# A change to a kernel

A Trainium2 kernel in raw Bass. Each change is traced through the code before it is run; then its result is given, and at the end why.

## The inputs

From the reference program:

~~~python
kernel_name = 'mk_cond_resid_d1_seqx_r4_586c96'
~~~

The reference program's inputs, by name, type and shape:

~~~text
x: float32 [128, 64, 1024]
cond_512: float32 [128, 128]
L0_cond_weights: float32 [4, 64, 64, 3]
L0_cond_biases: float32 [4, 64]
L0_cond_mod_w: float32 [4, 64, 128]
L0_cond_mod_b: float32 [4, 64]
~~~

## The kernel

This version passes the check below. Parts that the changes do not touch are left out, as marked.

~~~python
from contextlib import ExitStack
import concourse.bass as bass
from concourse import mybir
ALU = mybir.AluOpType
ACT = mybir.ActivationFunctionType
F32 = mybir.dt.float32
F32R = mybir.dt.float32r
B = 128
C = 64
NG = 4
NGR = B // NG
NC = NG * C
Q = 2
NQ = B // Q
L2 = 512
XW = L2 + 4
EC = 32
XR = 4
XH = 3
TR = 3
NP = 4
ND = 2
EPS = 1e-8 * (C * 9)
PROLOGUE = [(0, 0), (0, 1), (0, 2), (0, 3), (1, 0), (1, 1), (0, 4), (0, 5), (0, 6)]
FIRST = [[(1, 2), (1, 3)], [(1, 4), (1, 5), (1, 6)], [(2, 0), (2, 1)], [(2, 2), (2, 3)]]
SLOTS = [[(1, 4), (1, 5), (1, 6)], [(2, 0), (2, 1)], [(2, 2)], [(2, 3)]]
def units_of(b):
    g, i = divmod(b, NG)
    return [(g + d, u) for d, u in (SLOTS if g else FIRST)[i] if g + d < NGR]
ORDER = PROLOGUE + [x for b in range(B) for x in units_of(b)]
PLACE = {x: n for n, x in enumerate(ORDER)}
def build(nc, xin, xe, cw, a2, b1, q3, ed, wt, mwt, bb, st, eye, out):
    with ExitStack() as ctx:
        def sb(name, shape, dt=F32):
            return ctx.enter_context(nc.sbuf_tensor(name, shape, dt))
        def sem(name):
            return ctx.enter_context(nc.semaphore(name))
        X = sb("X", [128, XR, Q, XW])
        xh = sb("xh", [128, XH, Q, XW], F32R)
        xl = sb("xl", [128, XH, Q, XW], F32R)
        T = sb("T", [128, TR, Q, L2])
        Wf = sb("Wf", [128, 2, 5, 128])
        W = sb("W", [128, 2, 5, 2, 2, 2, 128], F32R)
        Gf = sb("Gf", [128, 2, 4, 128])
        Gh = sb("Gh", [128, 2, 4, 128], F32R)
        Gl = sb("Gl", [128, 2, 3, 128], F32R)
        Q2f = sb("Q2f", [128, 2, 3, 128])
        Q2h = sb("Q2h", [128, 2, 3, 128], F32R)
        Q2l = sb("Q2l", [128, 2, 2, 128], F32R)
        Q3f = sb("Q3f", [128, 2, 2, 128])
        Q3h = sb("Q3h", [128, 2, 2, 128], F32R)
        Q3l = sb("Q3l", [128, 2, 128], F32R)
        ID = sb("ID", [128, 2, 128])
# ... lines 54 to 62 left out
        E = sb("E", [128, 4, 3, 128])
        BB = sb("BB", [128, 2, 4])
        EYE = sb("EYE", [128, C])
        S = sb("S", [128, 4, B])
        AA = sb("AA", [128, 4, B])
        DD = sb("DD", [128, 4, B])
        RR = sb("RR", [128, 4, B])
# ... lines 70 to 77 left out
        cv = sb("cv", [128, B])
# ... lines 79 to 81 left out
        XE = sb("XE", [128, B, 9])
        EP = sb("EP", [128, B, 4])
        ZE = sb("ZE", [128, EC, 8])
        Y = sb("Y", [128, EC, 14])
        U = sb("U", [128, EC, 12])
        HH = sb("HH", [128, EC, 12])
        b1s = sb("b1s", [128, 14, C])
        Tw = T[0:64].rearrange("p s q k -> p (s q k)")
        WT = Tw[:, 0:768].rearrange("p (l t m) -> p l t m", l=4, t=3)
        SQ = Tw[:, 768:2304].rearrange("p (l t m) -> p l t m", l=4, t=3)
        flat = lambda t, a, e: t[:].rearrange("p a b -> p (a b)")[:, a:e]
        flat3 = lambda t, a, e: t[:].rearrange("p a v b -> p (a v b)")[:, a:e]
        MW = flat3(Gf, 0, 512).rearrange("p (l m) -> p l m", l=4)
        ST = flat3(Gf, 512, 512 + B)
        b1p = flat3(Wf, 0, 14 * C)
        b1w = flat(b1s, 0, 14 * C)
        XS = flat(b1s, 0, 9 * EC).rearrange("p (b n) -> p b n", n=9)
        XB = flat(b1s, 9 * EC, 18 * EC).rearrange("p (b n) -> p b n", n=9)
        Y1 = flat(AA, 0, 13 * EC).rearrange("p (b n) -> p b n", n=13)
        Y2 = flat(RR, 0, 12 * EC).rearrange("p (b n) -> p b n", n=12)
        def psum(name):
            return ctx.enter_context(nc.psum_tensor(name, [128, 512], F32))
        po = [psum("po0"), psum("po1")]
        pg = [psum(f"pg{i}") for i in range(NP)]
        pe_ = psum("pe")
        ps = psum("ps")
        s_in = {n: sem("i_" + n) for n in ("mwt", "st", "bb", "wt", "q3", "a2", "cw", "b1", "ed", "xe", "eye")}
        s_x = [sem(f"x{i}") for i in range(XR)]
        s_st = [sem(f"st{i}") for i in range(TR)]
        s_w = [sem("w0"), sem("w1")]
        s_xh, s_xl = sem("xh"), sem("xl")
        s_o, s_t, s_fin = sem("o"), sem("t"), sem("fin")
        s_c, s_ce = sem("c"), sem("ce")
        s_q3f, s_q3h, s_q3l = sem("q3f"), sem("q3h"), sem("q3l")
        s_q2h, s_q2l, s_gh, s_gl, s_wh, s_wl = (sem(n) for n in ("q2h", "q2l", "gh", "gl", "wh", "wl"))
        s_id = sem("id")
        s_e, s_ed = sem("e"), sem("ed")
        s_a2, s_cl, s_b1d = sem("a2l"), sem("cl"), sem("b1d")
        s_pp, s_ch, s_one, s_ms, s_sq, s_ss, s_sc, s_k0, s_b1, s_bs = (
            sem(n) for n in ("pp", "ch", "one", "ms", "sq", "ss", "sc", "k0", "b1", "bs"))
        SC_S, SC_SQ2, SC_A2, SC_D32, SC_A, SC_K1, SC_D, SC_K2, SC_K3, SC_CV = range(1, 11)
        K_A2, K_C, K_B1, K_B1D = 1, 2, 3, 4
        r32 = lambda ap: ap.bitcast(F32)
        def bc(ap, n):
            return ap.unsqueeze(2).to_broadcast([ap.shape[0], ap.shape[1], n])
        def bc2(ap, n):
            return ap.rearrange("p (a b) -> p a b", a=2).unsqueeze(2).to_broadcast([ap.shape[0], 2, n * C, 2])
        def split_mm(eng, o, wh_, wl_, rh, rl, first, last):
            eng.matmul(o, wh_, rh, start=first, stop=False)
            eng.matmul(o, wh_, rl, start=False, stop=False)
            return eng.matmul(o, wl_, rh, start=False, stop=last)
        def lone_mm(eng, o, wh_, wl_, r, first, last):
            eng.matmul(o, wh_, r, start=first, stop=False)
            return eng.matmul(o, wl_, r, start=False, stop=last)
        def lone_low(eng, h, f):
            return eng.tensor_tensor(h, f, r32(h), ALU.subtract)
        gs = lambda ap, g: ap[:, g * NG:(g + 1) * NG]
        bank = lambda ap, v: ap[:, 0:256 * v].rearrange("p (a v m) -> p a v m", a=2, v=v)
        cols = lambda ap: ap.rearrange("p a (m b) -> p a m b", b=2) if len(ap.shape) == 3 else ap.rearrange(
            "p a v (m b) -> p a (v m) b", b=2)
        cnt = lambda g, u: PLACE[g, u] + 1
        q3b = lambda: q3s[:].rearrange("p v o -> p (v o)").unsqueeze(2).to_broadcast([128, 2 * C, 2])
        q3d = lambda g, a: D32[:, g * NG + 2 * a:g * NG + 2 * a + 2].unsqueeze(1).to_broadcast([128, 2 * C, 2])
        edge_at = {}
        for k in range(4):
            edge_at[(0, k)] = (0, k)
        for c in range(1, B // EC):
            for k in range(4):
                edge_at[(EC // NG * c - 5 + k, 3)] = (c, k)
        lo, hi = slice(0, 64), slice(64, 128)
        block = ctx.enter_context(nc.Block())
        @block.sync
        def _(sp):
            for n, dst, src in (("mwt", MW, mwt.rearrange("p (l m) -> p l m", l=4)),
                                ("b1", b1w[:, 2 * C:6 * C], b1),
                                ("bb", BB[:], bb.rearrange("p (k l) -> p k l", k=2)),
                                ("q3", q3s[:], q3.rearrange("p (k o) -> p k o", k=2)),
                                ("eye", EYE[:], eye)):
                sp.dma_start(dst, src).then_inc(s_in[n], 16)
            def load(n):
                if n >= XR:
                    sp.wait_ge(s_xl, n - XR + 1)
                sp.dma_start(X[:, n % XR], xin[n * Q:(n + 1) * Q].rearrange("b p k -> p b k")
                             ).then_inc(s_x[n % XR], 16)
            def store(n):
                sp.wait_ge(s_fin, n + 1)
                sp.dma_start(out[n * Q:(n + 1) * Q].rearrange("b p k -> p b k"), T[:, n % TR]
                             ).then_inc(s_st[n % TR], 16)
            def cross(g, part):
                w = r32(W[:, g % 2])
                a, e = (0, 2) if part == 0 else (2, 5)
                f = min(e, 4)
                sp.wait_ge(s_wh, 2 * g + part + 1)
                sp.wait_ge(s_wl, 2 * g + part + 1)
                sp.dma_start(w[hi, a:e, :, :, 1], w[lo, a:e, :, :, 0]).then_inc(s_w[g % 2], 16)
                sp.dma_start(w[lo, a + 1:f + 1, :, :, 1], w[hi, a:f, :, :, 0]).then_inc(s_w[g % 2], 16)
            for n in range(XR):
                load(n)
            sp.dma_start(XE[:], xe).then_inc(s_in["xe"], 16)
            cross(0, 0)
            cross(0, 1)
            for g in range(NGR):
                n = NG // Q * g
                if n + XR < NQ:
                    load(n + XR)
                if n:
                    store(n - 1)
                if n + 1 + XR < NQ:
                    load(n + 1 + XR)
                if g + 1 < NGR:
                    cross(g + 1, 0)
                    cross(g + 1, 1)
                store(n)
            store(NQ - 1)
            for i in range(TR):
                sp.wait_ge(s_st[i], 16 * len(range(i, NQ, TR)))
        @block.tensor
        def _(pe):
            def conv(b):
                g, i = divmod(b, NG)
                n, q = divmod(b, Q)
                if i == 0:
                    pe.wait_ge(s_wh, 2 * g + 2)
                    pe.wait_ge(s_wl, 2 * g + 2)
                    pe.wait_ge(s_w[g % 2], 2 * 16 * ND * (g // 2 + 1))
                if q == 0:
                    pe.wait_ge(s_xh, n + 1)
                    pe.wait_ge(s_xl, n + 1)
                if b >= 2:
                    pe.wait_ge(s_t, b - 1)
                for j in range(5):
                    w = [W[:, g % 2, j, t, i // 2].rearrange("p r (o b) -> p (r o) b", b=2)[:, :, i % 2] for t in range(2)]
                    m = split_mm(pe, po[b % 2][:, :], w[0], w[1], xh[:, n % XH, q, j:j + L2], xl[:, n % XH, q, j:j + L2],
                                 j == 0, j == 4)
                m.then_inc(s_o, 1)
            def unit(g, u):
                n = PLACE[g, u]
                o = [bank(pg[n % NP], 1)[:, :, 0]] if u in (1, 6) else [bank(pg[n % NP], 2)[:, :, v] for v in range(2)]
                if n >= NP:
                    pe.wait_ge(s_ce, n - NP + 1)
                def a_(o, p, d, first, last):
                    w = [t[:, 256 * p + 128 * d:256 * p + 128 * d + 128] for t in (A2h, A2l)]
                    if p == 0:
                        return split_mm(pe, o, *w, Q3h[:, :, 0], Q3l[:], first, last)
                    return lone_mm(pe, o, *w, Q3h[:, :, 1], first, last)
                def b_(o, v, p, first, last):
                    if p < 2:
                        w = [t[:, 2 * v - p + 1].rearrange("p r i -> p (r i)") for t in (B1h, B1l)]
                        return split_mm(pe, o, *w, Q2h[:, :, p], Q2l[:, :, p], first, last)
                    w = [t[:, v - 1].rearrange("p r i -> p (r i)") for t in (B1dh, B1dl)]
                    return lone_mm(pe, o, *w, Q2h[:, :, 2], first, last)
                def c_(o, v, p, first, last):
                    d = v - p
                    if p < 3:
                        return split_mm(pe, o, Ch[:, d, :], Cl[:, d, :], Gh[:, :, p], Gl[:, :, p], first, last)
                    return lone_mm(pe, o, Ch[:, 2 + d, :], Cl[:, 2 + d, :], Gh[:, :, 3], first, last)
                if u == 0:
                    pe.wait_ge(s_q3h, g + 1)
                    pe.wait_ge(s_q3l, 2 * g + 2)
                    a_(o[0], 0, 0, True, True)
                    a_(o[1], 0, 1, True, False)
                    m = a_(o[1], 1, 0, False, True)
                elif u == 1:
                    m = a_(o[0], 1, 1, True, True)
                elif u == 2:
                    pe.wait_ge(s_q2h, 2 * g + 2)
                    pe.wait_ge(s_q2l, 2 * g + 2)
                    b_(o[0], 0, 0, True, False)
                    b_(o[0], 0, 1, False, True)
                    b_(o[1], 1, 0, True, False)
                    b_(o[1], 1, 1, False, False)
                    if g == 0:
                        pe.wait_ge(s_b1d, 1)
                    m = b_(o[1], 1, 2, False, True)
                elif u == 3:
                    b_(o[0], 2, 0, True, False)
                    b_(o[0], 2, 1, False, False)
                    b_(o[0], 2, 2, False, True)
                    m = b_(o[1], 3, 2, True, True)
                elif u == 4:
                    pe.wait_ge(s_gh, 2 * g + 1)
                    pe.wait_ge(s_gl, 3 * g + 1)
                    c_(o[0], 0, 0, True, True)
                    c_(o[1], 1, 0, True, False)
                    m = c_(o[1], 1, 1, False, True)
                elif u == 5:
                    pe.wait_ge(s_gh, 2 * g + 2)
                    pe.wait_ge(s_gl, 3 * g + 3)
                    c_(o[0], 2, 1, True, False)
                    c_(o[0], 2, 2, False, True)
                    c_(o[1], 3, 2, True, False)
                    m = c_(o[1], 3, 3, False, True)
                else:
                    m = c_(o[0], 4, 3, True, True)
                m.then_inc(s_c, 1)
            def edge(c, k):
                pe.wait_ge(s_ed, 5 * c + k + 1)
                if k == 0:
                    for t in range(3):
                        m = pe.matmul(pe_[:, 0:7 * EC], E[:, 0, t, :], XS[:, :, t:t + 7], start=t == 0, stop=t == 2)
                elif k == 1:
                    pe.matmul(pe_[:, 0:7 * EC], E[:, 1, 0, :], ZE[:, :, 1:8], start=True, stop=False)
                    pe.matmul(pe_[:, 0:7 * EC], E[:, 1, 2, :], ZE[:, :, 0:7], start=False, stop=True)
                    m = pe.matmul(pe_[:, 7 * EC:13 * EC], E[:, 1, 1, :], ZE[:, :, 1:7], start=True, stop=True)
                elif k == 2:
                    for t in range(3):
                        m = pe.matmul(pe_[:, 0:10 * EC], E[:, 2, t, :], U[:, :, t:t + 10], start=t == 0, stop=t == 2)
                else:
                    for t in range(3):
                        m = pe.matmul(pe_[:, 0:4 * EC], E[:, 3, t, :], XB[:, :, t:t + 7:2], start=t == 0, stop=t == 2)
                m.then_inc(s_e, 1)
# ... lines 293 to 297 left out
            def energy(l):
                o = pe_[:, 0:128] if l == 2 else ps[:, l * 128:l * 128 + 128]
                for t in range(3):
                    m = pe.matmul(o, SQ[:, l, t], tmp[0:64, l, :], start=t == 0, stop=t == 2)
                return m
# ... lines 303 to 329 left out
            for b in range(B):
                for x in units_of(b):
                    unit(*x)
                conv(b)
                if divmod(b, NG) in edge_at:
                    edge(*edge_at[divmod(b, NG)])
        @block.scalar
        def _(act):
            for n, dst, src in (("st", ST, st), ("wt", WT, wt.rearrange("p (l t m) -> p l t m", l=4, t=3)),
                                ("a2", A2f[:], a2), ("cw", Cf[:], cw.rearrange("p (d m) -> p d m", d=4)),
                                ("ed", E[:], ed.rearrange("p (l t m) -> p l t m", l=4, t=3))):
                act.dma_start(dst, src).then_inc(s_in[n], 16)
            def x_high(n):
                act.wait_ge(s_x[n % XR], 16 * (n // XR + 1))
                if n >= XH:
                    act.wait_ge(s_o, Q * (n - XH + 1))
                act.copy(xh[:, n % XH], X[:, n % XR]).then_inc(s_xh, 1)
            def t_out(b):
                n = b // Q
                act.wait_ge(s_o, b + 1)
                if b % Q == 0 and n >= TR:
                    act.wait_ge(s_st[n % TR], 16 * (n // TR))
                act.activation(T[:, n % TR, b % Q], po[b % 2][:, :], ACT.Identity,
                               bias=cv[:, b:b + 1], scale=DD[:, 3, b:b + 1]).then_inc(s_t, 1)
            def q3_high(g):
                act.wait_ge(s_q3f, g + 1)
                if g:
                    act.wait_ge(s_c, cnt(g - 1, 1))
                act.copy(Q3h[:], Q3f[:]).then_inc(s_q3h, 1)
            def high(g, u):
                act.wait_ge(s_ce, cnt(g, u))
                if u < 2:
                    v = slice(0, 2) if u == 0 else slice(2, 3)
                    if g:
                        act.wait_ge(s_c, cnt(g - 1, 3))
                    act.copy(Q2h[:, :, v], Q2f[:, :, v]).then_inc(s_q2h, 1)
                elif u < 4:
                    v = slice(0, 2) if u == 2 else slice(2, 4)
                    if g:
                        act.wait_ge(s_c, cnt(g - 1, 6))
                    act.copy(Gh[:, :, v], Gf[:, :, v]).then_inc(s_gh, 1)
                else:
                    v = slice(0, 2) if u == 4 else slice(2, 5)
                    if g >= 2:
                        act.wait_ge(s_o, NG * (g - 1))
                    act.copy(W[:, g % 2, v, 0, :, 0].rearrange("p v a m -> p a v m"), Wf[:, :, v]).then_inc(s_wh, 1)
            act.wait_ge(s_one, 1)
            act.activation(one[:], one[:], ACT.Sqrt)
# ... lines 378 to 381 left out
            act.wait_ge(s_in["a2"], 16)
            act.copy(A2h[:], A2f[:]).then_inc(s_k0, 1)
            for l in (0, 1):
                act.activation(pairs(l), twice(l), ACT.Square)
# ... lines 386 to 391 left out
            act.wait_ge(s_in["cw"], 16)
            act.copy(Ch[:], Cf[:]).then_inc(s_k0, 1)
            q3_high(0)
            act.wait_ge(s_sc, SC_A)
# ... lines 396 to 398 left out
            act.copy(B1h[:, :, 0, :], b1s[:, 0:11:2, :])
            act.copy(B1h[:, :, 1, :], b1s[:, 2:13:2, :]).then_inc(s_k0, 1)
            high(0, 0)
            high(0, 1)
            for r in range(2):
                p = slice(64 * r, 64 * r + 64)
                for h in range(2):
                    a = 2 + 2 * h + r
                    act.copy(B1dh[p, 0:2, h, :], b1s[p, a:a + 5:4, :])
                m = act.copy(B1dh[p, 2, :, :], b1s[p, 10 + r, :].unsqueeze(1).to_broadcast([64, 2, C]))
            m.then_inc(s_k0, 1)
            q3_high(1)
            x_high(0)
            high(0, 2)
            high(0, 3)
            high(1, 0)
            high(1, 1)
            high(0, 4)
            high(0, 6)
            x_high(1)
            q3_high(2)
            for b in range(B):
                g, i = divmod(b, NG)
                if b == 1:
                    act.wait_ge(s_sc, SC_CV)
                if b:
                    t_out(b - 1)
                if b % Q == 0 and b // Q + 2 < NQ:
                    x_high(b // Q + 2)
                for x in units_of(b):
                    if x[1] != 5:
                        high(*x)
                if i == 3 and g + 3 < NGR:
                    q3_high(g + 3)
            t_out(B - 1)
        @block.gpsimd
        def _(pool):
            pool.memset(one[:], 1.0).then_inc(s_one, 1)
            pool.memset(b1w[:, 0:2 * C], 0.0)
            pool.memset(b1w[:, 6 * C:14 * C], 0.0)
            pool.memset(b1p, 0.0).then_inc(s_ms, 1)
            for d in range(2):
                pool.memset(r32(W[lo, d, 0, :, :, 1]), 0.0)
            for t in (ZE, Y, U, HH):
                m = pool.memset(t[:], 0.0)
            m.then_inc(s_ms, 1)
            pool.wait_ge(s_ms, 2)
            def q3_full(g):
                if g:
                    pool.wait_ge(s_q3h, g)
                    pool.wait_ge(s_q3l, 2 * g)
                for a in range(2):
                    m = pool.tensor_tensor(Q3f[:, a].rearrange("p v (o b) -> p (v o) b", b=2), q3b(), q3d(g, a), ALU.mult)
                m.then_inc(s_q3f, 1)
            def q3_low(g):
                pool.wait_ge(s_q3h, g + 1)
                pool.tensor_tensor(Q3l[:], Q3f[:, :, 0], r32(Q3h[:, :, 0]), ALU.subtract).then_inc(s_q3l, 1)
                pool.wait_ge(s_q3l, 2 * g + 1)
                lone_low(pool, Q3h[hi, :, 1], Q3f[hi, :, 1]).then_inc(s_q3l, 1)
                pool.wait_ge(s_q3l, 2 * g + 2)
            def low(g, u):
                if u == 0:
                    pool.wait_ge(s_q2h, 2 * g + 1)
                    pool.tensor_tensor(Q2l[:], Q2f[:, :, 0:2], r32(Q2h[:, :, 0:2]), ALU.subtract).then_inc(s_q2l, 1)
                elif u == 1:
                    pool.wait_ge(s_q2h, 2 * g + 2)
                    pool.wait_ge(s_q2l, 2 * g + 1)
                    lone_low(pool, Q2h[hi, :, 2], Q2f[hi, :, 2]).then_inc(s_q2l, 1)
                    pool.wait_ge(s_q2l, 2 * g + 2)
                elif u == 2:
                    pool.wait_ge(s_gh, 2 * g + 1)
                    pool.tensor_tensor(Gl[:, :, 0:2], Gf[:, :, 0:2], r32(Gh[:, :, 0:2]), ALU.subtract).then_inc(s_gl, 1)
                elif u == 3:
                    pool.wait_ge(s_gh, 2 * g + 2)
                    pool.tensor_tensor(Gl[:, :, 2], Gf[:, :, 2], r32(Gh[:, :, 2]), ALU.subtract).then_inc(s_gl, 1)
                    pool.wait_ge(s_gl, 3 * g + 2)
                    lone_low(pool, Gh[hi, :, 3], Gf[hi, :, 3]).then_inc(s_gl, 1)
                    pool.wait_ge(s_gl, 3 * g + 3)
            def identity(g):
                if g:
                    pool.wait_ge(s_ce, cnt(g - 1, 5))
                pool.tensor_tensor(cols(ID[:]), EYE[:].unsqueeze(1).unsqueeze(3).to_broadcast([128, 2, C, 2]),
                                   bc2(gs(inv3, g), 1), ALU.mult).then_inc(s_id, 1)
            def finish(n):
                pool.wait_ge(s_t, Q * (n + 1))
                pool.wait_ge(s_ed, 5 * (n * Q // EC) + 5)
                e = T[:, n % TR, :, :]
                pool.tensor_copy(e[:, :, 0:2], EP[:, n * Q:(n + 1) * Q, 0:2])
                pool.tensor_copy(e[:, :, L2 - 2:L2], EP[:, n * Q:(n + 1) * Q, 2:4]).then_inc(s_fin, 1)
            pool.wait_ge(s_k0, K_B1)
            for h in range(2):
                m = pool.tensor_tensor(B1l[:, :, h, :], b1s[:, 2 * h:2 * h + 11:2, :], r32(B1h[:, :, h, :]), ALU.subtract)
            m.then_inc(s_b1, 1)
            q3_full(1)
            q3_low(1)
            pool.tensor_tensor(Cl[:], Cf[:], r32(Ch[:]), ALU.subtract).then_inc(s_cl, 1)
            pool.wait_ge(s_sc, SC_D)
            pool.wait_ge(s_in["eye"], 16)
            identity(0)
            low(1, 0)
            low(1, 1)
            q3_full(2)
            q3_low(2)
            for b in range(B):
                g, i = divmod(b, NG)
                if i == 0 and g + 1 < NGR:
                    identity(g + 1)
                for x in units_of(b):
                    if x[1] < 4:
                        low(*x)
                if i == 2 and g + 3 < NGR:
                    q3_full(g + 3)
                if i == 3 and g + 3 < NGR:
                    q3_low(g + 3)
                if b % Q == 1 and b > Q:
                    finish(b // Q - 1)
            finish(NQ - 1)
        @block.vector
        def _(dve):
            chain = [0]
            def link(ins):
                chain[0] += 1
                ins.then_inc(s_ch, 1)
                dve.wait_ge(s_ch, chain[0])
            def reached(ins):
                ins.then_inc(s_sc, 1)
            tt = dve.tensor_tensor
            bias = lambda l: BB[:, 0, l:l + 1]
            def x_low(n):
                dve.wait_ge(s_xh, n + 1)
                tt(xl[:, n % XH], X[:, n % XR], r32(xh[:, n % XH]), ALU.subtract).then_inc(s_xl, 1)
            def full(g, u):
                n = PLACE[g, u]
                dve.wait_ge(s_c, n + 1)
                src = pg[n % NP]
                if u < 2:
                    if g:
                        dve.wait_ge(s_q2h, 2 * g - 1 + u)
                        dve.wait_ge(s_q2l, 2 * g - 1 + u)
                    if u == 0:
                        m = tt(cols(Q2f[:, :, 0:2]), cols(bank(src, 2)), bc2(gs(D21, g), 2), ALU.mult)
                    else:
                        m = tt(cols(Q2f[:, :, 2]), cols(bank(src, 1)), bc2(gs(D21, g), 1), ALU.mult)
                elif u < 4:
                    if g:
                        dve.wait_ge(s_gh, 2 * g - 3 + u)
                        dve.wait_ge(s_gl, 3 * g - 2 if u == 2 else 3 * g)
                    m = tt(cols(Gf[:, :, 2 * u - 4:2 * u - 2]), cols(bank(src, 2)), bc2(gs(D10c, g), 2), ALU.mult)
                elif u < 6:
                    if g:
                        dve.wait_ge(s_wh, 2 * g - 5 + u)
                    m = tt(cols(Wf[:, :, 2 * u - 8:2 * u - 6]), cols(bank(src, 2)), bc2(gs(S[:, 0], g), 2), ALU.mult)
                    if u == 5:
                        link(m)
                        dve.wait_ge(s_id, g + 1)
                        m = tt(Wf[lo, :, 2], Wf[lo, :, 2], ID[lo], ALU.add)
                else:
                    m = tt(cols(Wf[:, :, 4]), cols(bank(src, 1)), bc2(gs(S[:, 0], g), 1), ALU.mult)
                m.then_inc(s_ce, 1)
            def w_low(g, part):
                v = slice(0, 2) if part == 0 else slice(2, 5)
                dve.wait_ge(s_wh, 2 * g + part + 1)
                w = [W[:, g % 2, v, t, :, 0].rearrange("p v a m -> p a v m") for t in range(2)]
                tt(w[1], Wf[:, :, v], r32(w[0]), ALU.subtract).then_inc(s_wl, 1)
            def edge_in(c):
                cs = slice(c * EC, (c + 1) * EC)
                tt(XS, XE[:, cs, :], bc(S[:, 0, cs], 9), ALU.mult).then_inc(s_ed, 1)
            def edge(c, k):
                cs = slice(c * EC, (c + 1) * EC)
                dve.wait_ge(s_e, 4 * c + k + 1)
                if k == 0:
                    v = Y1[:, :, 0:7]
                    link(tt(v, pe_[:, 0:7 * EC].rearrange("p (b n) -> p b n", n=7), bc(b0z[:, cs], 7), ALU.add))
                    tt(ZE[lo, :, 1:8], v[lo], bc(D10[lo, cs], 7), ALU.mult)
                    tt(ZE[hi, :, 0:7], v[hi], bc(D10[hi, cs], 7), ALU.mult).then_inc(s_ed, 1)
                elif k == 1:
                    v = Y1[:, :, :]
                    tt(v[:, :, 0:7], pe_[:, 0:7 * EC].rearrange("p (b n) -> p b n", n=7),
                       bc(S[:, 1, cs], 7), ALU.mult)
                    link(tt(v[:, :, 7:13], pe_[:, 7 * EC:13 * EC].rearrange("p (b n) -> p b n", n=6),
                            bc(S[:, 1, cs], 6), ALU.mult))
                    for h, o in ((lo, 1), (hi, 0)):
                        dve.tensor_scalar(Y[h, :, o:o + 13:2], v[h, :, 0:7], BB[h, 0, 1:2], None, ALU.add)
                        m = dve.tensor_scalar(Y[h, :, o + 1:o + 12:2], v[h, :, 7:13], BB[h, 0, 1:2], None, ALU.add)
                    link(m)
                    link(tt(Y1[:, :, 0:13], Y[:, :, 1:14], Y[:, :, 0:13], ALU.add))
                    link(tt(Y2[:, :, 0:12], Y1[:, :, 1:13], Y1[:, :, 0:12], ALU.add))
                    link(tt(Y1[:, :, 0:11], Y2[:, :, 1:12], Y2[:, :, 0:11], ALU.add))
                    for h, o in ((lo, 1), (hi, 0)):
                        m = dve.scalar_tensor_tensor(out=U[h, :, o:o + 11], in0=Y1[h, :, 0:11], scalar=0.25,
                                                     in1=bc(S[h, 2, cs], 11), op0=ALU.mult, op1=ALU.mult)
                    m.then_inc(s_ed, 1)
                elif k == 2:
                    v = Y1[:, :, 0:10]
                    link(tt(v, pe_[:, 0:10 * EC].rearrange("p (b n) -> p b n", n=10), bc(DD[:, 2, cs], 10), ALU.mult))
                    for h, o in ((lo, 2), (hi, 0)):
                        m = dve.tensor_scalar(HH[h, :, o:o + 10], v[h], BB[h, 0, 2:3], None, ALU.add)
                    link(m)
                    link(tt(Y1[:, :, 0:11], HH[:, :, 1:12], HH[:, :, 0:11], ALU.add))
                    link(tt(Y2[:, :, 0:10], Y1[:, :, 1:11], Y1[:, :, 0:10], ALU.add))
                    link(tt(Y1[:, :, 0:9], Y2[:, :, 1:10], Y2[:, :, 0:9], ALU.add))
                    dve.scalar_tensor_tensor(out=XB, in0=Y1[:, :, 0:9], scalar=0.125, in1=bc(S[:, 3, cs], 9),
                                             op0=ALU.mult, op1=ALU.mult).then_inc(s_ed, 1)
                else:
                    v = Y1[:, :, 0:4]
                    link(tt(v, pe_[:, 0:4 * EC].rearrange("p (b n) -> p b n", n=4), bc(DD[:, 3, cs], 4), ALU.mult))
                    for h, n, x in ((lo, 0, 1), (hi, 2, 4)):
                        for r, d in ((0, lo), (1, hi)):
                            m = dve.scalar_tensor_tensor(
                                out=EP[d, cs, n:n + 2], in0=v[h, :, r:r + 3:2], scalar=BB[h, 0, 3:4],
                                in1=XE[h, cs, x + r:x + r + 3:2], op0=ALU.add, op1=ALU.add)
                    m.then_inc(s_ed, 1)
            def newton(l):
                link(tt(tmp[:, l], RR[:, l], RR[:, l], ALU.mult))
                link(tt(tmp[:, l], tmp[:, l], AA[:, l], ALU.mult))
                link(dve.tensor_scalar(tmp[:, l], tmp[:, l], -0.5, 1.5, ALU.mult, ALU.add))
                link(tt(DD[:, l], tmp[:, l], RR[:, l], ALU.mult))
            psv = ps[:, :].rearrange("p (l b) -> p l b", l=4)
            bsum = [b1w, b1p, 0]
            def static_sums(k):
                for _ in range(k):
                    src, dst, n = bsum
                    a, e = 2 * C, (7 + n) * C
                    tt(dst[:, a:e], src[:, a:e], src[:, a - C:e - C], ALU.add).then_inc(s_bs, 1)
                    dve.wait_ge(s_bs, n + 1)
                    bsum[:] = dst, src, n + 1
# ... lines 625 to 636 left out
            dve.wait_ge(s_k0, K_A2)
            tt(A2l[:], A2f[:], r32(A2h[:]), ALU.subtract).then_inc(s_a2, 1)
            dve.wait_ge(s_ss, 2)
            link(dve.reciprocal(RR[:, 2], RR[:, 2]))
# ... lines 641 to 650 left out
            dve.wait_ge(s_q3h, 1)
            tt(Q3l[:], Q3f[:, :, 0], r32(Q3h[:, :, 0]), ALU.subtract).then_inc(s_q3l, 1)
            lone_low(dve, Q3h[hi, :, 1], Q3f[hi, :, 1]).then_inc(s_q3l, 1)
            static_sums(2)
            full(0, 0)
            full(0, 1)
            dve.wait_ge(s_q2h, 1)
            tt(Q2l[:], Q2f[:, :, 0:2], r32(Q2h[:, :, 0:2]), ALU.subtract).then_inc(s_q2l, 1)
            dve.wait_ge(s_q2h, 2)
            lone_low(dve, Q2h[hi, :, 2], Q2f[hi, :, 2]).then_inc(s_q2l, 1)
            dve.wait_ge(s_k0, K_B1D)
            for r in range(2):
# ... lines 663 to 678 left out
            dve.wait_ge(s_gh, 1)
            tt(Gl[:, :, 0:2], Gf[:, :, 0:2], r32(Gh[:, :, 0:2]), ALU.subtract).then_inc(s_gl, 1)
            dve.wait_ge(s_gh, 2)
            tt(Gl[:, :, 2], Gf[:, :, 2], r32(Gh[:, :, 2]), ALU.subtract).then_inc(s_gl, 1)
            lone_low(dve, Gh[hi, :, 3], Gf[hi, :, 3]).then_inc(s_gl, 1)
            link(dve.reciprocal(RR[:, 3], RR[:, 3]))
            newton(slice(3, 4))
            reached(tt(inv3[:], AA[:, 3], DD[:, 3], ALU.mult))
            full(1, 0)
            full(1, 1)
            dve.tensor_scalar(tmp[:, 1], S[:, 2], bias(1), 2.0, ALU.mult, ALU.mult)
            dve.wait_ge(s_pp, 4)
            link(tt(kt[lo], pe_[0:64, 0:128], D21[lo], ALU.mult))
            reached(tt(tmp[lo, 1], tmp[lo, 1], kt[lo], ALU.add))
            full(0, 4)
            w_low(0, 0)
            full(0, 5)
            full(0, 6)
            w_low(0, 1)
            x_low(0)
            dve.wait_ge(s_pp, 5)
            link(tt(kt[lo], pe_[0:64, 0:128], DD[lo, 2, :], ALU.mult))
            link(dve.tensor_scalar(kt[lo], kt[lo], BB[lo, 0, 2:3], None, ALU.add))
            reached(tt(tmp[lo, 3], kt[lo], S[lo, 3, :], ALU.mult))
            link(tt(b0z[:], AA[:, 0], DD[:, 0], ALU.mult))
            tt(D10[:], DD[:, 0], DD[:, 1], ALU.mult)
            dve.tensor_scalar(b0z[:], b0z[:], bias(0), None, ALU.mult)
            dve.wait_ge(s_pp, 6)
            link(tt(cv[lo], pe_[0:64, 0:128], DD[lo, 3, :], ALU.mult))
            link(dve.tensor_scalar(cv[lo], cv[lo], BB[lo, 0, 3:4], None, ALU.add))
            reached(dve.tensor_copy(cv[hi], cv[lo]))
            x_low(1)
            dve.wait_ge(s_in["xe"], 16)
            dve.wait_ge(s_ms, 2)
            edge_in(0)
            for b in range(B):
                g, i = divmod(b, NG)
                if b % Q == 0 and b // Q + 2 < NQ:
                    x_low(b // Q + 2)
                for x in units_of(b):
                    full(*x)
                if (x := units_of(b)) and x[0][1] == 4:
                    w_low(x[0][0], 0)
                    w_low(x[0][0], 1)
                if (g, i) in edge_at:
                    c, k = edge_at[g, i]
                    edge(c, k)
                    if k == 3 and c + 1 < B // EC:
                        edge_in(c + 1)
def layouts(x, cond_512, w, bia, mw, mb):
    import numpy as np
    f = np.float32
    B, C, L = x.shape
    xp = np.zeros((B, C, L + 8), f); xp[:, :, 4:L + 4] = x
    xin = np.ascontiguousarray(xp.reshape(B, C, L // 2 + 4, 2).transpose(0, 3, 1, 2)).reshape(B, 128, L // 2 + 4)
    xe = np.concatenate([xp[:, :, 3:12], xp[:, :, L - 4:L + 5]], axis=1).transpose(1, 0, 2)
    cw = np.zeros((2, C, 4, 2, C), f)
    for d in range(2):
        for r in range(2):
            for h in range(2):
                t = 2 * d + h - r
                if 0 <= t < 3: cw[r, :, d, h, :] = w[0, :, :, t]
                if 2 * d + h < 3: cw[r, :, 2 + d, h, :] = w[0, :, :, 2 * d + h]
    a2 = np.zeros((2, C, 8, C), f)
    for s in range(4):
        a2[:, :, 4 + s, :] = w[2, :, :, min(s, 2)]
    for s in range(4):
        for r in range(2):
            if 0 <= s - r < 3: a2[r, :, s, :] = w[2, :, :, s - r]
    b1 = np.zeros((2, C, 4, C), f)
    for s in range(4):
        for r in range(2):
            if 0 <= s - r < 3: b1[r, :, s, :] = w[1, :, :, 2 - (s - r)].T
    q3 = np.zeros((2, C, 2, C), f)
    for p in range(2):
        for r in range(2):
            q3[r, :, p, :] = w[3, :, :, min(2 * p + r, 2)].T
    ed = np.zeros((2, C, 4, 3, 2, C), f)
    for s in range(2):
        ed[s, :, :, :, s, :] = w.transpose(2, 0, 3, 1)
        ed[s, :, 1, :, s, :] = w[1].transpose(0, 2, 1)
    wt = w.transpose(2, 0, 3, 1)
    mwt = np.stack([mw.transpose(2, 0, 1)] * 2, axis=2)
    bb = np.stack([bia.T, mb.T], axis=1)
    bb = np.concatenate([bb, bb], axis=0)
    out = dict(xin=xin, xe=xe, cw=cw.reshape(128, 512), a2=a2.reshape(128, 512), b1=b1.reshape(128, 4 * 64),
               q3=q3.reshape(128, 128), ed=ed.reshape(128, 12 * 128), wt=wt.reshape(64, 12 * 64),
               mwt=mwt.reshape(128, 512), bb=bb.reshape(128, 8), st=cond_512.T, eye=np.eye(128, C, dtype=f))
    return {k: np.ascontiguousarray(v) for k, v in out.items()}
_ORDER = ["xin", "xe", "cw", "a2", "b1", "q3", "ed", "wt", "mwt", "bb", "st", "eye"]
def kernel(x, cond_512, L0_cond_weights, L0_cond_biases, L0_cond_mod_w, L0_cond_mod_b):
    import numpy as np
    import concourse.bacc as bacc
    from concourse.bass_utils import run_bass_kernel_spmd
    d = layouts(*(np.asarray(a) for a in (x, cond_512, L0_cond_weights, L0_cond_biases, L0_cond_mod_w,
                                          L0_cond_mod_b)))
    nc = bacc.Bacc("TRN2", target_bir_lowering=False, num_devices=1)
    arrays = {f"in_{n}": d[n] for n in _ORDER}
    args = [nc.dram_tensor(f"in_{n}", d[n].shape, F32, kind="ExternalInput").ap() for n in _ORDER]
    out = nc.dram_tensor("out_0", (B, 128, L2), F32, kind="ExternalOutput").ap()
    build(nc, *args, out)
    r = run_bass_kernel_spmd(nc, [arrays], core_ids=[0])
    o = r.results[0]["out_0"].reshape(B, 2, C, L2).transpose(0, 2, 3, 1).reshape(B, C, 2 * L2)
    return np.ascontiguousarray(o)
~~~

## The check

Each version is built for the chip and then run in the instruction-level simulator with its race detector on. The run must end, and the outputs must be finite and agree with the reference within bounds. A version can fail by a data race, a semaphore race, a deadlock, NaN or inf, wrong values, a read of memory that it has not written, or a refusal by the build. The simulator fills memory that was never written with NaN and refuses most reads of bytes that still belong to an earlier tile. The race detector takes semaphore waits and drains, with what follows from them, as order. Queue order serves between TensorE's matmuls and transposes, except in the row-tile case below; on another engine it does not order a compute instruction's write after an earlier compute instruction's read, whatever the distance. It also counts as data races, when nothing orders them, two engines on one PSUM bank and 32-partition quadrant, reads included; two matmuls from different row tiles of one tiling mode into one bank and quadrant; and two Pool instructions in which different Q7 cores both read or both write the same 16 partitions, the cores being counted from each operand's start partition. A wait on an engine's compute instruction covers its earlier compute instructions. Most reads of SBUF or PSUM bytes last written under another tensor's name are refused, padding included.

## Change 1, to the kernel above

~~~diff
--- before.py
+++ after.py
@@ -13,10 +13,11 @@
 Q = 2
 NQ = B // Q
 L2 = 512
-XW = L2 + 4
+HW = L2 // 2 + 2
+XW = 3 * HW
 EC = 32
-XR = 4
-XH = 3
+XR = 3
+XH = 2
 TR = 3
 NP = 4
 ND = 2
@@ -38,9 +39,13 @@
         X = sb("X", [128, XR, Q, XW])
         xh = sb("xh", [128, XH, Q, XW], F32R)
         xl = sb("xl", [128, XH, Q, XW], F32R)
+        M = sb("M", [128, 2, 256])
         T = sb("T", [128, TR, Q, L2])
         Wf = sb("Wf", [128, 2, 5, 128])
         W = sb("W", [128, 2, 5, 2, 2, 2, 128], F32R)
+        Vf = sb("Vf", [128, 3, 128])
+        V = sb("V", [128, 2, 2, 2, 2, 128], F32R)
+        Vx = sb("Vx", [128, 2, 128], F32R)
         Gf = sb("Gf", [128, 2, 4, 128])
         Gh = sb("Gh", [128, 2, 4, 128], F32R)
         Gl = sb("Gl", [128, 2, 3, 128], F32R)
@@ -104,13 +109,15 @@
         po = [psum("po0"), psum("po1")]
         pg = [psum(f"pg{i}") for i in range(NP)]
         pe_ = psum("pe")
-        ps = psum("ps")
+        pm = psum("pm")
+        ps = pm
         s_in = {n: sem("i_" + n) for n in ("mwt", "st", "bb", "wt", "q3", "a2", "cw", "b1", "ed", "xe", "eye")}
         s_x = [sem(f"x{i}") for i in range(XR)]
         s_st = [sem(f"st{i}") for i in range(TR)]
         s_w = [sem("w0"), sem("w1")]
-        s_xh, s_xl = sem("xh"), sem("xl")
-        s_o, s_t, s_fin = sem("o"), sem("t"), sem("fin")
+        s_ab, s_xh, s_xl, s_mm, s_m = sem("ab"), sem("xh"), sem("xl"), sem("mm"), sem("m")
+        s_vf, s_vh, s_vl, s_v = sem("vf"), sem("vh"), sem("vl"), [sem("v0"), sem("v1")]
+        s_o, s_td, s_tf, s_fin = sem("o"), sem("td"), sem("tf"), sem("fin")
         s_c, s_ce = sem("c"), sem("ce")
         s_q3f, s_q3h, s_q3l = sem("q3f"), sem("q3h"), sem("q3l")
         s_q2h, s_q2l, s_gh, s_gl, s_wh, s_wl = (sem(n) for n in ("q2h", "q2l", "gh", "gl", "wh", "wl"))
@@ -147,7 +154,7 @@
             edge_at[(0, k)] = (0, k)
         for c in range(1, B // EC):
             for k in range(4):
-                edge_at[(EC // NG * c - 5 + k, 3)] = (c, k)
+                edge_at[(EC // NG * c - 5 + k, 2)] = (c, k)
         lo, hi = slice(0, 64), slice(64, 128)
         block = ctx.enter_context(nc.Block())
         @block.sync
@@ -161,7 +168,7 @@
             def load(n):
                 if n >= XR:
                     sp.wait_ge(s_xl, n - XR + 1)
-                sp.dma_start(X[:, n % XR], xin[n * Q:(n + 1) * Q].rearrange("b p k -> p b k")
+                sp.dma_start(X[:, n % XR, :, 0:2 * HW], xin[n * Q:(n + 1) * Q].rearrange("b p k -> p b k")
                              ).then_inc(s_x[n % XR], 16)
             def store(n):
                 sp.wait_ge(s_fin, n + 1)
@@ -175,11 +182,19 @@
                 sp.wait_ge(s_wl, 2 * g + part + 1)
                 sp.dma_start(w[hi, a:e, :, :, 1], w[lo, a:e, :, :, 0]).then_inc(s_w[g % 2], 16)
                 sp.dma_start(w[lo, a + 1:f + 1, :, :, 1], w[hi, a:f, :, :, 0]).then_inc(s_w[g % 2], 16)
+            def cross_sums(g):
+                w, v = r32(W[:, g % 2]), r32(V[:, g % 2])
+                sp.wait_ge(s_vh, 2 * g + 2)
+                sp.wait_ge(s_vl, 2 * g + 2)
+                sp.dma_start(v[hi, :, :, 1], v[lo, :, :, 0]).then_inc(s_v[g % 2], 16)
+                sp.dma_start(v[lo, 0, :, 1], w[hi, 0, :, 1, 0]).then_inc(s_v[g % 2], 16)
+                sp.dma_start(v[lo, 1, :, 1], r32(Vx[hi])).then_inc(s_v[g % 2], 16)
             for n in range(XR):
                 load(n)
             sp.dma_start(XE[:], xe).then_inc(s_in["xe"], 16)
             cross(0, 0)
             cross(0, 1)
+            cross_sums(0)
             for g in range(NGR):
                 n = NG // Q * g
                 if n + XR < NQ:
@@ -191,6 +206,7 @@
                 if g + 1 < NGR:
                     cross(g + 1, 0)
                     cross(g + 1, 1)
+                    cross_sums(g + 1)
                 store(n)
             store(NQ - 1)
             for i in range(TR):
@@ -207,13 +223,28 @@
                 if q == 0:
                     pe.wait_ge(s_xh, n + 1)
                     pe.wait_ge(s_xl, n + 1)
-                if b >= 2:
-                    pe.wait_ge(s_t, b - 1)
-                for j in range(5):
-                    w = [W[:, g % 2, j, t, i // 2].rearrange("p r (o b) -> p (r o) b", b=2)[:, :, i % 2] for t in range(2)]
-                    m = split_mm(pe, po[b % 2][:, :], w[0], w[1], xh[:, n % XH, q, j:j + L2], xl[:, n % XH, q, j:j + L2],
-                                 j == 0, j == 4)
-                m.then_inc(s_o, 1)
+                def part(o, blocks, x):
+                    for j, v in enumerate(blocks):
+                        w = [(W[:, g % 2, v, t, i // 2] if v < 5 else V[:, g % 2, v - 5, t]
+                              ).rearrange("p r (o b) -> p (r o) b", b=2)[:, :, i % 2] for t in range(2)]
+                        m = split_mm(pe, o, w[0], w[1], *[t[:, n % XH, q, x + j:x + j + o.shape[1]] for t in (xh, xl)],
+                                     j == 0, j == len(blocks) - 1)
+                    return m
+                if n % 2 == 0:
+                    if g:
+                        pe.wait_ge(s_tf, 2 * g - 1 + q)
+                    part(po[b % 2][:, :], (0, 1, 2, 3, 4), 0).then_inc(s_o, 1)
+                    return
+                k = b // NG * 2 + q
+                if q == 0:
+                    pe.wait_ge(s_v[g % 2], 16 * 3 * (g // 2 + 1))
+                pe.wait_ge(s_vl, 2 * g + 2)
+                if k:
+                    pe.wait_ge(s_m, k)
+                part(pm[:, 0:256], (5, 6, 4), HW).then_inc(s_mm, 1)
+                pe.wait_ge(s_td, 2 * g + 1 + q)
+                part(po[b % 2][:, 0:256], (0, 2, 4), 0)
+                part(po[b % 2][:, 256:512], (1, 3), 2 * HW).then_inc(s_o, 1)
             def unit(g, u):
                 n = PLACE[g, u]
                 o = [bank(pg[n % NP], 1)[:, :, 0]] if u in (1, 6) else [bank(pg[n % NP], 2)[:, :, v] for v in range(2)]
@@ -340,17 +371,36 @@
                                 ("ed", E[:], ed.rearrange("p (l t m) -> p l t m", l=4, t=3))):
                 act.dma_start(dst, src).then_inc(s_in[n], 16)
             def x_high(n):
-                act.wait_ge(s_x[n % XR], 16 * (n // XR + 1))
+                if n % 2:
+                    act.wait_ge(s_ab, n + 1)
+                else:
+                    act.wait_ge(s_x[n % XR], 16 * (n // XR + 1))
                 if n >= XH:
                     act.wait_ge(s_o, Q * (n - XH + 1))
-                act.copy(xh[:, n % XH], X[:, n % XR]).then_inc(s_xh, 1)
+                w = XW if n % 2 else 2 * HW
+                act.copy(xh[:, n % XH, :, 0:w], X[:, n % XR, :, 0:w]).then_inc(s_xh, 1)
+            def m_out(b):
+                k = b // NG * 2 + b % Q
+                act.wait_ge(s_mm, k + 1)
+                if k >= 2:
+                    act.wait_ge(s_tf, k - 1)
+                act.activation(M[:, k % 2, :], pm[:, 0:256], ACT.Identity,
+                               bias=cv[:, b:b + 1], scale=DD[:, 3, b:b + 1]).then_inc(s_m, 1)
+            def sums_high(g):
+                act.wait_ge(s_vf, g + 1)
+                if g >= 2:
+                    act.wait_ge(s_o, NG * (g - 1))
+                act.copy(V[:, g % 2, :, 0, 0], Vf[:, 0:3:2]).then_inc(s_vh, 1)
+                if g:
+                    act.wait_ge(s_v[(g - 1) % 2], 16 * 3 * ((g - 1) // 2 + 1))
+                act.copy(Vx[:, 0], Vf[:, 1]).then_inc(s_vh, 1)
             def t_out(b):
                 n = b // Q
                 act.wait_ge(s_o, b + 1)
                 if b % Q == 0 and n >= TR:
                     act.wait_ge(s_st[n % TR], 16 * (n // TR))
                 act.activation(T[:, n % TR, b % Q], po[b % 2][:, :], ACT.Identity,
-                               bias=cv[:, b:b + 1], scale=DD[:, 3, b:b + 1]).then_inc(s_t, 1)
+                               bias=cv[:, b:b + 1], scale=DD[:, 3, b:b + 1]).then_inc(s_td, 1)
             def q3_high(g):
                 act.wait_ge(s_q3f, g + 1)
                 if g:
@@ -415,22 +465,25 @@
             high(1, 1)
             high(0, 4)
             high(0, 6)
-            x_high(1)
+            sums_high(0)
             q3_high(2)
             for b in range(B):
                 g, i = divmod(b, NG)
                 if b == 1:
                     act.wait_ge(s_sc, SC_CV)
-                if b:
+                if b and b % NG in (1, 2):
                     t_out(b - 1)
-                if b % Q == 0 and b // Q + 2 < NQ:
-                    x_high(b // Q + 2)
+                if b % Q == 0 and b // Q + 1 < NQ:
+                    x_high(b // Q + 1)
                 for x in units_of(b):
                     if x[1] != 5:
                         high(*x)
+                    if x[1] == 6:
+                        sums_high(x[0])
+                if i >= 2:
+                    m_out(b)
                 if i == 3 and g + 3 < NGR:
                     q3_high(g + 3)
-            t_out(B - 1)
         @block.gpsimd
         def _(pool):
             pool.memset(one[:], 1.0).then_inc(s_one, 1)
@@ -443,6 +496,13 @@
                 m = pool.memset(t[:], 0.0)
             m.then_inc(s_ms, 1)
             pool.wait_ge(s_ms, 2)
+            def x_parts(n):
+                pool.wait_ge(s_x[n % XR], 16 * (n // XR + 1))
+                x = X[:, n % XR]
+                pool.tensor_tensor(x[:, :, 2 * HW:3 * HW], x[:, :, 1:HW + 1], x[:, :, HW:2 * HW], ALU.subtract
+                                   ).then_inc(s_ab, 1)
+                pool.wait_ge(s_ab, n)
+                pool.tensor_tensor(x[:, :, 0:HW], x[:, :, 0:HW], x[:, :, HW:2 * HW], ALU.subtract).then_inc(s_ab, 1)
             def q3_full(g):
                 if g:
                     pool.wait_ge(s_q3h, g)
@@ -480,11 +540,12 @@
                 pool.tensor_tensor(cols(ID[:]), EYE[:].unsqueeze(1).unsqueeze(3).to_broadcast([128, 2, C, 2]),
                                    bc2(gs(inv3, g), 1), ALU.mult).then_inc(s_id, 1)
             def finish(n):
-                pool.wait_ge(s_t, Q * (n + 1))
+                pool.wait_ge(s_tf if n % 2 else s_td, Q * (n // 2 + 1))
                 pool.wait_ge(s_ed, 5 * (n * Q // EC) + 5)
                 e = T[:, n % TR, :, :]
-                pool.tensor_copy(e[:, :, 0:2], EP[:, n * Q:(n + 1) * Q, 0:2])
-                pool.tensor_copy(e[:, :, L2 - 2:L2], EP[:, n * Q:(n + 1) * Q, 2:4]).then_inc(s_fin, 1)
+                a, z, d = (0, 255, 256) if n % 2 else (0, L2 - 2, 1)
+                pool.tensor_copy(e[:, :, a:a + d + 1:d], EP[:, n * Q:(n + 1) * Q, 0:2])
+                pool.tensor_copy(e[:, :, z:z + d + 1:d], EP[:, n * Q:(n + 1) * Q, 2:4]).then_inc(s_fin, 1)
             pool.wait_ge(s_k0, K_B1)
             for h in range(2):
                 m = pool.tensor_tensor(B1l[:, :, h, :], b1s[:, 2 * h:2 * h + 11:2, :], r32(B1h[:, :, h, :]), ALU.subtract)
@@ -497,12 +558,15 @@
             identity(0)
             low(1, 0)
             low(1, 1)
+            x_parts(1)
             q3_full(2)
             q3_low(2)
             for b in range(B):
                 g, i = divmod(b, NG)
                 if i == 0 and g + 1 < NGR:
                     identity(g + 1)
+                if i == 1 and g + 1 < NGR:
+                    x_parts(b // Q + 3)
                 for x in units_of(b):
                     if x[1] < 4:
                         low(*x)
@@ -526,7 +590,20 @@
             bias = lambda l: BB[:, 0, l:l + 1]
             def x_low(n):
                 dve.wait_ge(s_xh, n + 1)
-                tt(xl[:, n % XH], X[:, n % XR], r32(xh[:, n % XH]), ALU.subtract).then_inc(s_xl, 1)
+                w = XW if n % 2 else 2 * HW
+                tt(xl[:, n % XH, :, 0:w], X[:, n % XR, :, 0:w], r32(xh[:, n % XH, :, 0:w]), ALU.subtract).then_inc(s_xl, 1)
+            def t_out(b):
+                n, q = divmod(b, Q)
+                k = b // NG * 2 + q
+                dve.wait_ge(s_m, k + 1)
+                dve.wait_ge(s_o, b + 1)
+                if q == 0 and n >= TR:
+                    dve.wait_ge(s_st[n % TR], 16 * (n // TR))
+                dve.scalar_tensor_tensor(out=T[:, n % TR, q].rearrange("p (e k) -> p e k", e=2),
+                                         in0=po[b % 2][:, :].rearrange("p (e k) -> p e k", e=2),
+                                         scalar=DD[:, 3, b:b + 1],
+                                         in1=M[:, k % 2, :].unsqueeze(1).to_broadcast([128, 2, 256]),
+                                         op0=ALU.mult, op1=ALU.add).then_inc(s_tf, 1)
             def full(g, u):
                 n = PLACE[g, u]
                 dve.wait_ge(s_c, n + 1)
@@ -560,6 +637,16 @@
                 dve.wait_ge(s_wh, 2 * g + part + 1)
                 w = [W[:, g % 2, v, t, :, 0].rearrange("p v a m -> p a v m") for t in range(2)]
                 tt(w[1], Wf[:, :, v], r32(w[0]), ALU.subtract).then_inc(s_wl, 1)
+            def sums(g):
+                dve.wait_ge(s_ce, cnt(g, 5))
+                if g:
+                    dve.wait_ge(s_vh, 2 * g)
+                tt(Vf[:], Wf[:, 1, 0:3], Wf[:, 1, 1:4], ALU.add).then_inc(s_vf, 1)
+            def sums_low(g):
+                dve.wait_ge(s_vh, 2 * g + 1)
+                tt(V[:, g % 2, :, 1, 0], Vf[:, 0:3:2], r32(V[:, g % 2, :, 0, 0]), ALU.subtract).then_inc(s_vl, 1)
+                dve.wait_ge(s_vh, 2 * g + 2)
+                tt(Vx[hi, 1], Vf[hi, 1], r32(Vx[hi, 0]), ALU.subtract).then_inc(s_vl, 1)
             def edge_in(c):
                 cs = slice(c * EC, (c + 1) * EC)
                 tt(XS, XE[:, cs, :], bc(S[:, 0, cs], 9), ALU.mult).then_inc(s_ed, 1)
@@ -694,8 +781,10 @@
             w_low(0, 0)
             full(0, 5)
             full(0, 6)
+            sums(0)
             w_low(0, 1)
             x_low(0)
+            sums_low(0)
             dve.wait_ge(s_pp, 5)
             link(tt(kt[lo], pe_[0:64, 0:128], DD[lo, 2, :], ALU.mult))
             link(dve.tensor_scalar(kt[lo], kt[lo], BB[lo, 0, 2:3], None, ALU.add))
@@ -707,30 +796,37 @@
             link(tt(cv[lo], pe_[0:64, 0:128], DD[lo, 3, :], ALU.mult))
             link(dve.tensor_scalar(cv[lo], cv[lo], BB[lo, 0, 3:4], None, ALU.add))
             reached(dve.tensor_copy(cv[hi], cv[lo]))
-            x_low(1)
             dve.wait_ge(s_in["xe"], 16)
             dve.wait_ge(s_ms, 2)
             edge_in(0)
             for b in range(B):
                 g, i = divmod(b, NG)
-                if b % Q == 0 and b // Q + 2 < NQ:
-                    x_low(b // Q + 2)
+                if i in (3, 0) and b:
+                    t_out(b - 1)
                 for x in units_of(b):
                     full(*x)
-                if (x := units_of(b)) and x[0][1] == 4:
-                    w_low(x[0][0], 0)
-                    w_low(x[0][0], 1)
+                    if x[1] == 5:
+                        sums(x[0])
+                    if x[1] == 6:
+                        w_low(x[0], 0)
+                        w_low(x[0], 1)
+                        sums_low(x[0])
+                if b % Q == 0 and b // Q + 1 < NQ:
+                    x_low(b // Q + 1)
                 if (g, i) in edge_at:
                     c, k = edge_at[g, i]
                     edge(c, k)
                     if k == 3 and c + 1 < B // EC:
                         edge_in(c + 1)
+            t_out(B - 1)
 def layouts(x, cond_512, w, bia, mw, mb):
     import numpy as np
     f = np.float32
     B, C, L = x.shape
     xp = np.zeros((B, C, L + 8), f); xp[:, :, 4:L + 4] = x
-    xin = np.ascontiguousarray(xp.reshape(B, C, L // 2 + 4, 2).transpose(0, 3, 1, 2)).reshape(B, 128, L // 2 + 4)
+    xin = xp.reshape(B // 4, 2, 2, C, L // 2 + 4, 2).transpose(0, 1, 2, 5, 3, 4).copy()
+    xin[:, 1] = xin[:, 1].reshape(B // 4, 2, 2, C, HW, 2).transpose(0, 1, 2, 3, 5, 4).reshape(B // 4, 2, 2, C, 2 * HW)
+    xin = xin.reshape(B, 128, 2 * HW)
     xe = np.concatenate([xp[:, :, 3:12], xp[:, :, L - 4:L + 5]], axis=1).transpose(1, 0, 2)
     cw = np.zeros((2, C, 4, 2, C), f)
     for d in range(2):
@@ -778,5 +874,7 @@
     out = nc.dram_tensor("out_0", (B, 128, L2), F32, kind="ExternalOutput").ap()
     build(nc, *args, out)
     r = run_bass_kernel_spmd(nc, [arrays], core_ids=[0])
-    o = r.results[0]["out_0"].reshape(B, 2, C, L2).transpose(0, 2, 3, 1).reshape(B, C, 2 * L2)
+    o = r.results[0]["out_0"].reshape(B // 4, 2, 2, 2, C, L2).copy()
+    o[:, 1] = o[:, 1].reshape(B // 4, 2, 2, C, 2, L2 // 2).transpose(0, 1, 2, 3, 5, 4).reshape(B // 4, 2, 2, C, L2)
+    o = o.transpose(0, 1, 2, 4, 5, 3).reshape(B, C, 2 * L2)
     return np.ascontiguousarray(o)
~~~

### Trace

1. The hunks in order, without judgement.
 - Constants: `HW=258`, `XW=774`, `XR=3`, `XH=2`.
 - New SBUF tensors `M`, `Vf`, `V`, `Vx`. `pm` replaces the bank `ps`, and `ps = pm`.
 - Semaphores `s_ab, s_mm, s_m, s_vf, s_vh, s_vl, s_v`; `s_t` becomes `s_td`/`s_tf`.
 - Edges move from `i=3` to `i=2`.
 - SP: load width 516, and `cross_sums`.
 - PE: odd tiles use three short convolutions, one of them through `pm`.
 - ACT: new `x_high` widths, `m_out`, `sums_high`; `t_out` only for even tiles.
 - Pool: `x_parts`, strided `finish`.
 - DVE: `t_out` for odd tiles, `sums`, `sums_low`, `x_low` one tile ahead.
 - Host: odd tiles are deinterleaved on the way in and reinterleaved on the way out.

2. Algebra. With a = even and b = odd positions, `(5,6,4)` at `HW` gives M = (W0+W1)b[k]+(W2+W3)b[k+1]+W4b[k+2]. `(0,2,4)` at 0 reads a-b, so adding M leaves W0a[k]+W1b[k]+W2a[k+1]+W3b[k+1]+W4a[k+2], the even output. `(1,3)` at `2 * HW` reads a[k+1]-b[k]; adding M gives W0b[k]+W1a[k+1]+W2b[k+1]+W3a[k+2]+W4b[k+2], the odd output. Does the slice `x[:, :, 1:HW+1]` spoil it? Only index 257 mixes in b[0], and the reads stop at 256. Correct.

3. Does V match the r=1 half of W? `cross` makes Wr1[hi,v]=Wr0[lo,v], Wr1[lo,v+1]=Wr0[hi,v], Wr1[lo,0]=0. The sums needed are: hi = low-half sums (`v[hi, :, :, 1]`); lo block 0 = Wr0[hi,0] (`w[hi, 0, :, 1, 0]`, with a=1 as odd tiles use); lo block 1 = Wr0[hi,1]+Wr0[hi,2], which is `Vf[hi,1]`, carried by `Vx`. `Vf[:, 0:3:2]` gives 0+1 and 2+3. Every V byte that PE reads is written. The residual identity is already in `Wf[lo,:,2]`, as `sums` waits `cnt(g, 5)`.

4. Does the second `start=True` in `po[b % 2]` destroy columns 0:256? The Trainium skill's PSUM page says that the start flag clears only written bits over the bank, not data. The first group is finished by then, so its values stay. The moving slices are 256 wide and end at 515, 257 and 772, inside 774.

5. PSUM reuse. Even b=4g+q waits `s_tf >= 2g-1+q`, which is the drain of b-2 (k=2g-2+q). Odd waits `s_td >= 2g+1+q`, the drain of b=4g+q. `pm` waits `s_m >= k`. For k=0, `pm` holds old statistics. Some of their reads are in lines left out, but the printed later results use `pe_`, and conv(2) waits `s_vl >= 2`, late in the DVE prologue, and `s_v`, behind ACT's `sums_high(0)`. Banks: 2+4+1+1=8.

6. X ring. load(3) waits `s_xl >= 1`, load(4) waits 2, load(63) waits 61; each is x_low(n-3). `x_parts(1)`: the first subtract raises `s_ab` to 1, the wait for 1 passes, the second raises it to 2, and x_high(1) wants 2. For n=3 the values are 3 and 4. The in-place second subtract could overtake the first one's read of `x[1:HW+1]`; `pool.wait_ge(s_ab, n)` closes that. xh slot n%2 waits `s_o >= 2(n-1)`, and PE had waited on `s_xl` for tile n-2, so both PE and DVE readers are done. Calls `x_parts(b // Q + 3)` run from 3 (b=1) to 63 (b=121).

7. Vf, V, Vx reuse. Is `sums(g)` ordered after the DVE's own earlier read of Vf in `sums_low(g-1)`? ACT's read is covered by `s_vh >= 2g`; for DVE, the `link(m)` inside `full(g,5)` waits on the DVE's own chain, covering all earlier DVE instructions. V slot g%2: ACT waits `s_o >= 4(g-1)`, after all of group g-2, whose PE waited `s_v`. DVE's low write follows through `s_vh`, and SP's through `s_vh`/`s_vl`. Vx[:,0] waits for all 48 increments of group g-1, which also imply `s_vl >= 2g`. The next Wf write in full(g+1,4) follows `sums(g)`, since `sums_low` waited `s_vh`, raised after `s_vf`.

8. DMA counts. Three DMAs of 16 per group on `s_v[g%2]`; g=0 and 1 want 48, g=31 wants 768. Group g+2 cannot add early, as its sources wait for convolutions of group g. Only full counts are used, as the Trainium skill's DMA page requires.

9. T and M. `m_out` k>=2 waits `s_tf >= k-1`, the read of M by k-2. DVE `t_out` waits `s_m`, `s_o` and the store of n-3. T slot 1 first held scratch: PE's use is covered by `s_o >= 3`, ACT's by `s_m`. The operation has one PSUM input and one SBUF input, legal under the vector limit. `finish` odd writes 0,256 and 255,511, which are outputs 0,1 and 510,511; it waits 2(n//2+1) on the right semaphore.

10. Deadlock, middle group g. Pool b=4g+1 runs x_parts(2g+3), needing load(2g+3), the first SP action of iteration g, needing x_low(2g) at DVE b=4g-2. Then finish(2g-1) needs t_out(4g-1) at DVE b=4g. DVE b=4g needs conv(4g-1), high(g+1,4) and high(g+1,6), and sums_high(g+1). ACT there waits x_parts(2g+1) (Pool 4g-3) and `s_v` of cross_sums(g), in SP iteration g-1 after store(2g-3) and load(2g+2), needing finish(2g-3) at Pool 4g-3 and x_low(2g-1) at DVE 4g-4. All lie earlier. At b=4g+2, ACT drains 4g+1, splits tile 2g+2 (conv 4g+1), then m_out; DVE only takes it at b=4g+3. Edges at `i=2` wait conv(4g+2), which needs `s_m >= 2g` and `s_td >= 2g+1`, both earlier.

11. Start and end. SP `cross_sums(0)` precedes load(3) and needs `sums_low(0)`, which needs only x tile 0 and ACT's `sums_high(0)` after high(0,6). x_high(1) is at b=0, x_parts(1) in Pool's prologue. FIRST puts (1,4)-(1,6) at b=1, and `sums(1)` comes before `full(1,6)`. At the end DVE runs t_out(127), so `s_tf` reaches 64 and finish(63) passes. ACT drains b=124,125.

12. Pool neighbours. `x_parts` spans all 128 partitions; every preceding `lone_low` from partition 64 is followed by its own wait, and every following one is preceded by a wait on a full-width Pool result. No unmatched core mapping remains.

13. Space. X grows by 2064 bytes, M 2048, Vf 1536, V 8192, Vx 1024, while xh and xl keep 12384 each: 14864 more. Printed tensors before the change sum to about 156.5 thousand bytes; the omitted names, sized by their use, add some 28 thousand. Near 200 thousand, it stays below about 213 thousand, though the hidden shapes are not certain.

14. Host. `xin[:, 1]` reshapes 516 into 258 pairs and swaps; the output reverses 2x256. Both match steps 2 and 9.

15. No fault was found. The riskiest new access is the rewrite of `Vf` on the DVE, closed by `link(m)` in `full(g,5)`; next is the in-place X subtract, closed by `pool.wait_ge(s_ab, n)`. The forecast is a pass, with residual doubt in unseen prologue lines and space.

Verdict before the run: it passes the check (chance of passing: 85 in 100).

### Result

The version passed the check. It also gave the right result on a Trainium2 chip.

## Why change 1 passed

A near version failed with a semaphore race:

~~~text
SemaphoreRace: Activation (I-7493) increments semaphore 130:t from 124 to 125 and is not ordered after Pool (I-8639)'s wait for it >= 124, which can be met by DVE (I-10480) (incremented it to 124) and also by this update: on hardware the wait may pass after either.
~~~

From that version to this one:

~~~diff
--- before.py
+++ after.py
@@ -118,5 +118,5 @@
         s_ab, s_xh, s_xl, s_mm, s_m = sem("ab"), sem("xh"), sem("xl"), sem("mm"), sem("m")
         s_vf, s_vh, s_vl, s_v = sem("vf"), sem("vh"), sem("vl"), [sem("v0"), sem("v1")]
-        s_o, s_t, s_fin = sem("o"), sem("t"), sem("fin")
+        s_o, s_td, s_tf, s_fin = sem("o"), sem("td"), sem("tf"), sem("fin")
         s_c, s_ce = sem("c"), sem("ce")
         s_q3f, s_q3h, s_q3l = sem("q3f"), sem("q3h"), sem("q3l")
@@ -232,6 +232,6 @@
                     return m
                 if n % 2 == 0:
-                    if b >= 2:
-                        pe.wait_ge(s_t, b - 1)
+                    if g:
+                        pe.wait_ge(s_tf, 2 * g - 1 + q)
                     part(po[b % 2][:, :], (0, 1, 2, 3, 4), 0).then_inc(s_o, 1)
                     return
@@ -243,5 +243,5 @@
                     pe.wait_ge(s_m, k)
                 part(pm[:, 0:256], (5, 6, 4), HW).then_inc(s_mm, 1)
-                pe.wait_ge(s_t, b - 1)
+                pe.wait_ge(s_td, 2 * g + 1 + q)
                 part(po[b % 2][:, 0:256], (0, 2, 4), 0)
                 part(po[b % 2][:, 256:512], (1, 3), 2 * HW).then_inc(s_o, 1)
@@ -384,5 +384,5 @@
                 act.wait_ge(s_mm, k + 1)
                 if k >= 2:
-                    act.wait_ge(s_t, b // NG * NG - (2 - b % Q) + 1)
+                    act.wait_ge(s_tf, k - 1)
                 act.activation(M[:, k % 2, :], pm[:, 0:256], ACT.Identity,
                                bias=cv[:, b:b + 1], scale=DD[:, 3, b:b + 1]).then_inc(s_m, 1)
@@ -401,5 +401,5 @@
                     act.wait_ge(s_st[n % TR], 16 * (n // TR))
                 act.activation(T[:, n % TR, b % Q], po[b % 2][:, :], ACT.Identity,
-                               bias=cv[:, b:b + 1], scale=DD[:, 3, b:b + 1]).then_inc(s_t, 1)
+                               bias=cv[:, b:b + 1], scale=DD[:, 3, b:b + 1]).then_inc(s_td, 1)
             def q3_high(g):
                 act.wait_ge(s_q3f, g + 1)
@@ -541,5 +541,5 @@
                                    bc2(gs(inv3, g), 1), ALU.mult).then_inc(s_id, 1)
             def finish(n):
-                pool.wait_ge(s_t, Q * (n + 1))
+                pool.wait_ge(s_tf if n % 2 else s_td, Q * (n // 2 + 1))
                 pool.wait_ge(s_ed, 5 * (n * Q // EC) + 5)
                 e = T[:, n % TR, :, :]
@@ -604,5 +604,5 @@
                                          scalar=DD[:, 3, b:b + 1],
                                          in1=M[:, k % 2, :].unsqueeze(1).to_broadcast([128, 2, 256]),
-                                         op0=ALU.mult, op1=ALU.add).then_inc(s_t, 1)
+                                         op0=ALU.mult, op1=ALU.add).then_inc(s_tf, 1)
             def full(g, u):
                 n = PLACE[g, u]
~~~

With this change two engines drain the output tiles: ACT takes even tiles and DVE takes odd ones. The place most likely to break is the count of finished drains. The version stays right because ACT's `t_out` ends in `.then_inc(s_td, 1)`, DVE's ends in `.then_inc(s_tf, 1)`, and `pool.wait_ge(s_tf if n % 2 else s_td, Q * (n // 2 + 1))` picks the one engine that wrote tile n. For n=61 that is `s_tf` >= 62, which only DVE's drain of b=123 (k=61) can complete.

The near version put both engines on `s_t` and waited `Q * (n + 1)`, which is 124 for n=61. The message names that Pool wait, DVE's increment to 124 and ACT's to 125. The two are very likely the drains of b=123 and b=124. `conv(124)` there waited only `s_t` >= 123, and ACT's drain waits `s_o`, not DVE's drain of 123. ACT could therefore supply the 124th increment, and Pool could patch the tile's edges before DVE wrote it (not run). The deciding rule comes from the message: no update that is ordered neither after a wait nor after the increments it counts may be able to meet it. The PE and `m_out` waits were rewritten to the same per-engine counts.

The trace in hindsight. The forecast was right. Steps 5 and 9 decide it: `s_tf >= 2g-1+q` is DVE's drain of b-2, `s_td >= 2g+1+q` is ACT's drain of 4g+q, and M's reuse at `s_tf >= k-1` is exact. Neither step asks whether a second engine could raise the awaited count; step 9 says only "on the right semaphore", and step 15 ranks `Vf` and X above this risk. The sum of 14864 bytes in step 13 recounts correctly. Its 28 thousand for omitted tensors was a guess, and step 5's remark on old reads of `pm` leaned on left-out lines. The run settles both for the check: the kernel fits, and no race was found there.

To carry over. When a change divides one stage between two engines that nothing keeps in turn, check for each wait on its completion semaphore whether the other engine's increment could meet the value. A count per engine, awaited by the consumer of that engine's tile, closes it.
